# A change to a kernel

A Trainium2 kernel in Tile. Each change is traced through the code before it is run; then its result is given, and at the end why.

## The kernel

This version passes the check below.

~~~python
from contextlib import ExitStack
import concourse.bass as bass
import concourse.tile as tile
from concourse import mybir
from concourse.masks import make_identity
from concourse._compat import with_exitstack
F32 = mybir.dt.float32
I32 = mybir.dt.int32
AF = mybir.ActivationFunctionType
ALU = mybir.AluOpType
AX = mybir.AxisListType
P = 128
@with_exitstack
def kernel_body(
    ctx: ExitStack,
    tc: tile.TileContext,
    xT: bass.AP,
    ids0: bass.AP,
    ids1: bass.AP,
    a0: bass.AP,
    b0: bass.AP,
    w: bass.AP,
    wr: bass.AP,
    a1: bass.AP,
    b1: bass.AP,
    outT: bass.AP,
):
    nc = tc.nc
    D, NT = xT.shape
    O = outT.shape[0]
    NC = D // P
    NO = O // P
    E = wr.shape[2]
    R = P // E
    NB = ids1.shape[1]
    SEQ = NT // NB
    TB = 512
    NBLK = NT // TB
    NSUP = NBLK // 2
    BPB = TB // SEQ
    RANK = P // BPB
    NJ = TB // P
    HC = NC // 2
    HO = O // 2
    CG = 32
    NG = P // CG
    GT = TB // NG
    LANG_BIAS = 5.0
    SCALING = 2.0
    const = ctx.enter_context(tc.tile_pool(name="const", bufs=1))
    xpool = ctx.enter_context(tc.tile_pool(name="x", bufs=4))
    gpool = ctx.enter_context(tc.tile_pool(name="gather", bufs=2))
    one = ctx.enter_context(tc.tile_pool(name="one", bufs=1))
    small = ctx.enter_context(tc.tile_pool(name="small", bufs=2))
    hpool = ctx.enter_context(tc.tile_pool(name="hg", bufs=2))
    opool = ctx.enter_context(tc.tile_pool(name="o", bufs=2))
    ps_l = ctx.enter_context(tc.tile_pool(name="ps_l", bufs=4, space=bass.MemoryType.PSUM))
    ps_a = ctx.enter_context(tc.tile_pool(name="ps_a", bufs=2, space=bass.MemoryType.PSUM))
    ps_b = ctx.enter_context(tc.tile_pool(name="ps_b", bufs=2, space=bass.MemoryType.PSUM))
    ids_sb = const.tile([P, NBLK], I32, name="ids_sb")
    nc.sync.dma_start(ids_sb, ids0)
    pcol = const.tile([P, 1], I32, name="pcol")
    nc.gpsimd.iota(pcol, pattern=[[0, 1]], base=0, channel_multiplier=1)
    rcol_i = const.tile([P, 1], I32, name="rcol_i")
    nc.vector.tensor_scalar(rcol_i, pcol, RANK - 1, None, ALU.bitwise_and)
    rcol = const.tile([P, 1], F32, name="rcol")
    nc.vector.tensor_copy(rcol, rcol_i)
    idx = const.tile([P, NBLK], I32, name="idx")
    nc.vector.tensor_scalar(idx, ids_sb, float(RANK), rcol, ALU.mult, ALU.add)
    ga_t, gb_t, x_t = {}, {}, {}
    def gather(k):
        gb_t[k] = one.tile([P, D], F32, tag="gb", name=f"gb_{k}")
        nc.gpsimd.indirect_dma_start(
            out=gb_t[k],
            out_offset=None,
            in_=b0,
            in_offset=bass.IndirectOffsetOnAxis(ap=idx[:, k : k + 1], axis=0),
        )
        ga_t[k] = gpool.tile([P, D], F32, tag="ga", name=f"ga_{k}")
        nc.gpsimd.indirect_dma_start(
            out=ga_t[k],
            out_offset=None,
            in_=a0,
            in_offset=bass.IndirectOffsetOnAxis(ap=idx[:, k : k + 1], axis=0),
        )
    def load(k):
        x_t[k] = xpool.tile([P, NC, TB], F32, tag="x", name=f"x_{k}")
        h = NC // 2
        for i in range(2):
            nc.sync.dma_start(
                x_t[k][:, i * h : (i + 1) * h, :],
                xT[i * h * P : (i + 1) * h * P, k * TB : (k + 1) * TB].rearrange(
                    "(c p) t -> p c t", p=P
                ),
            )
    gather(0)
    load(0)
    gather(1)
    ids1_sb = const.tile([E, NB], I32, name="ids1_sb")
    nc.sync.dma_start(ids1_sb, ids1)
    wr_c = const.tile([P, NC, E], F32, name="wr_c")
    nc.sync.dma_start(wr_c, wr)
    a1_sb = const.tile([P, NC, P], F32, name="a1_sb")
    nc.sync.dma_start(a1_sb, a1)
    load(1)
    a_q = {}
    b1_sb = const.tile([P, O], F32, name="b1_sb")
    for i, j in ((1, 0), (1, 1), (0, 0), (0, 1)):
        a_q[i, j] = const.tile([P, HC, HO], F32, name=f"w_{i}{j}")
        nc.sync.dma_start(
            a_q[i, j], w[:, j * HC : (j + 1) * HC, i * HO : (i + 1) * HO]
        )
    nc.sync.dma_start(b1_sb, b1)
    ident = const.tile([P, P], F32, name="ident")
    make_identity(nc, ident)
    half_i = const.tile([P, 1], I32, name="half_i")
    nc.vector.tensor_scalar(half_i, pcol, RANK, None, ALU.bitwise_and)
    half = const.tile([P, 1], F32, name="half")
    nc.vector.tensor_copy(half, half_i)
    mask = const.tile([P, GT], F32, name="mask")
    nc.gpsimd.memset(mask[:, :SEQ], 0.0)
    nc.gpsimd.memset(mask[:, SEQ:], float(RANK))
    nc.vector.tensor_scalar(mask, mask, half, None, ALU.is_equal)
    wr_sb = const.tile([P, NC, CG], F32, name="wr_sb")
    nc.gpsimd.memset(wr_sb, 0.0)
    nc.gpsimd.tensor_copy(wr_sb[:, :, :E], wr_c)
    sel = const.tile([P, E], F32, name="sel")
    nc.gpsimd.memset(sel, 0.0)
    for gi in range(NG):
        nc.gpsimd.tensor_copy(
            sel[gi * CG : gi * CG + E, :], ident[gi * CG : gi * CG + E, gi * CG : gi * CG + E]
        )
    order_i = const.tile([P, NJ, E], I32, name="order_i")
    nc.gpsimd.iota(order_i, pattern=[[0, NJ], [-1, E]], base=E, channel_multiplier=0)
    order = const.tile([P, NJ, E], F32, name="order")
    nc.vector.tensor_copy(order, order_i)
    ecol = const.tile([E, 1], F32, name="ecol")
    nc.vector.tensor_copy(ecol, pcol[:E, :])
    lang = const.tile([E, NB], F32, name="lang")
    nc.vector.tensor_copy(lang, ids1_sb)
    bias = const.tile([P, NB], F32, name="bias")
    nc.gpsimd.memset(bias, 0.0)
    nc.vector.tensor_scalar(bias[:E, :], lang, ecol, LANG_BIAS, ALU.is_equal, ALU.mult)
    s_q = {n: const.tile([P, HC, HO], F32, name=f"s_{n}") for n in (1, 2, 4)}
    def weight_sums():
        for c in range(HC):
            nc.vector.tensor_tensor(s_q[1][:, c], a_q[1, 0][:, c], a_q[1, 1][:, c], ALU.add)
            nc.vector.tensor_tensor(a_q[1, 0][:, c], a_q[0, 0][:, c], a_q[1, 0][:, c], ALU.subtract)
            nc.vector.tensor_tensor(s_q[2][:, c], s_q[1][:, c], a_q[0, 0][:, c], ALU.subtract)
            nc.vector.tensor_tensor(s_q[4][:, c], a_q[0, 1][:, c], s_q[2][:, c], ALU.subtract)
        s_q[3] = a_q[1, 0]
    def first_of_max(logits, k, n):
        m = small.tile([P, NJ], F32, tag=f"m{n}", name=f"m{n}_{k}")
        nc.vector.tensor_reduce(m, logits, AX.X, ALU.max)
        c = small.tile([P, NJ, E], F32, tag=f"c{n}", name=f"c{n}_{k}")
        nc.vector.tensor_tensor(
            c, logits, m.unsqueeze(2).to_broadcast([P, NJ, E]), ALU.is_equal
        )
        nc.vector.tensor_tensor(c, c, order, ALU.mult)
        f = small.tile([P, NJ], F32, tag=f"f{n}", name=f"f{n}_{k}")
        nc.vector.tensor_reduce(f, c, AX.X, ALU.max)
        s = small.tile([P, NJ, E], F32, tag=f"s{n}", name=f"s{n}_{k}")
        nc.vector.tensor_tensor(s, c, f.unsqueeze(2).to_broadcast([P, NJ, E]), ALU.is_equal)
        return m, s
    def gates(k, lt):
        pl = ps_l.tile([P, NJ, E], F32, tag="l", name=f"pl_{k}")
        for j in range(NJ):
            nc.tensor.matmul(
                pl[:, j, :], lt[:, j * P : (j + 1) * P], sel, start=True, stop=True
            )
        l1 = small.tile([P, NJ, E], F32, tag="l1", name=f"l1_{k}")
        nc.vector.tensor_copy(l1, pl)
        m1, s1 = first_of_max(l1, k, 1)
        l2 = small.tile([P, NJ, E], F32, tag="l2", name=f"l2_{k}")
        nc.vector.scalar_tensor_tensor(l2, s1, -3.0e38, l1, ALU.mult, ALU.add)
        m2, s2 = first_of_max(l2, k, 2)
        d = small.tile([P, NJ], F32, tag="d", name=f"d_{k}")
        nc.vector.tensor_tensor(d, m2, m1, ALU.subtract)
        ex = small.tile([P, NJ], F32, tag="ex", name=f"ex_{k}")
        nc.scalar.activation(ex, d, AF.Exp)
        den = small.tile([P, NJ], F32, tag="den", name=f"den_{k}")
        nc.vector.tensor_scalar(den, ex, 1.0, None, ALU.add)
        w1 = small.tile([P, NJ], F32, tag="w1", name=f"w1_{k}")
        nc.vector.reciprocal(w1, den)
        nc.vector.tensor_scalar(w1, w1, SCALING, None, ALU.mult)
        w2 = small.tile([P, NJ], F32, tag="w2", name=f"w2_{k}")
        nc.vector.tensor_tensor(w2, ex, w1, ALU.mult)
        nc.vector.tensor_tensor(s1, s1, w1.unsqueeze(2).to_broadcast([P, NJ, E]), ALU.mult)
        nc.vector.tensor_tensor(s2, s2, w2.unsqueeze(2).to_broadcast([P, NJ, E]), ALU.mult)
        nc.vector.tensor_tensor(s1, s1, s2, ALU.add)
        g = one.tile([P, NJ * E, R], F32, tag="g", name=f"g_{k}")
        nc.vector.tensor_copy(
            g,
            s1.rearrange("p j e -> p (j e)").unsqueeze(2).to_broadcast([P, NJ * E, R]),
        )
        return g.rearrange("p (j e) r -> p j (e r)", j=NJ)
    hg_t, dhg_t = {}, {}
    def low_rank(k):
        st = {}
        per = TB // P
        def turn(g):
            def piece():
                if g == 0:
                    st["bt"] = one.tile([P, NC, P], F32, tag="bt", name=f"bt_{k}")
                pt = ps_l.tile([P, per, P], F32, tag="l", name=f"pt_{k}_{g}")
                for c in range(per):
                    cc = g * per + c
                    nc.tensor.transpose(pt[:, c, :], gb_t[k][:, cc * P : (cc + 1) * P], ident)
                nc.scalar.copy(st["bt"][:, g * per : (g + 1) * per, :], pt)
            return piece
        def project():
            pb = ps_l.tile([P, GT], F32, tag="l", name=f"pb_{k}")
            for c in range(NC):
                for gi in range(NG):
                    strip = slice(gi * CG, (gi + 1) * CG)
                    nc.tensor.matmul(
                        pb[strip, :],
                        st["bt"][:, c, strip],
                        x_t[k][:, c, gi * GT : (gi + 1) * GT],
                        start=(c == 0),
                        stop=(c == NC - 1),
                        tile_position=(0, gi * CG),
                    )
            st["bx"] = one.tile([P, GT], F32, tag="bx", name=f"bx_{k}")
            nc.vector.tensor_tensor(st["bx"], pb, mask, ALU.mult)
        def adapt(c0, n):
            def piece():
                px = [
                    ps_l.tile([P, n, GT], F32, tag="l", name=f"px_{k}_{c0}_{gi}")
                    for gi in range(NG)
                ]
                for c in range(n):
                    cc = c0 + c
                    for gi in range(NG):
                        strip = slice(gi * CG, (gi + 1) * CG)
                        nc.tensor.matmul(
                            px[gi][:, c, :],
                            ga_t[k][strip, cc * P : (cc + 1) * P],
                            st["bx"][strip, :],
                            start=True,
                            stop=True,
                            tile_position=(gi * CG, 0),
                        )
                for gi in range(NG):
                    xs = x_t[k][:, c0 : c0 + n, gi * GT : (gi + 1) * GT]
                    nc.vector.tensor_tensor(xs, px[gi], xs, ALU.add)
            return piece
        def route():
            plt = ps_l.tile([P, TB], F32, tag="l", name=f"plt_{k}")
            for c in range(NC):
                gi = c % NG
                nc.tensor.matmul(
                    plt[gi * CG : (gi + 1) * CG, :],
                    wr_sb[:, c, :],
                    x_t[k][:, c, :],
                    start=(c < NG),
                    stop=(c >= NC - NG),
                    tile_position=(0, gi * CG),
                )
            st["lt"] = one.tile([P, TB], F32, tag="lt", name=f"lt_{k}")
            nc.vector.tensor_tensor(
                st["lt"].rearrange("e (b s) -> e b s", b=BPB),
                plt.rearrange("e (b s) -> e b s", b=BPB),
                bias[:, k * BPB : (k + 1) * BPB].unsqueeze(2).to_broadcast([P, BPB, SEQ]),
                ALU.add,
            )
        def experts():
            ph = ps_l.tile([P, TB], F32, tag="l", name=f"ph_{k}")
            for c in range(NC):
                nc.tensor.matmul(
                    ph, a1_sb[:, c, :], x_t[k][:, c, :], start=(c == 0), stop=(c == NC - 1)
                )
            st["h"] = one.tile([P, TB], F32, tag="h", name=f"h_{k}")
            nc.scalar.copy(st["h"], ph)
        def gate():
            st["g"] = gates(k, st["lt"])
        def weigh():
            pg = ps_l.tile([P, NJ, P], F32, tag="l", name=f"pg_{k}")
            for j in range(NJ):
                nc.tensor.transpose(pg[:, j, :], st["g"][:, j, :], ident)
            hg_t[k] = hpool.tile([P, TB], F32, tag=f"hg{k % 2}", name=f"hg_{k}")
            nc.vector.tensor_tensor(
                hg_t[k], pg.rearrange("p j t -> p (j t)"), st["h"], ALU.mult
            )
            if k % 2 == 1:
                dhg_t[k // 2] = hpool.tile([P, TB], F32, tag="dhg", name=f"dhg_{k}")
                nc.vector.tensor_tensor(dhg_t[k // 2], hg_t[k - 1], hg_t[k], ALU.subtract)
        return (
            [turn(g) for g in range(NC // per)]
            + [project]
            + [adapt(c, per) for c in range(0, NC, per)]
            + [route, experts, gate, weigh]
        )
    def low_rank_pair(s):
        p0, p1 = low_rank(2 * s), low_rank(2 * s + 1)
        return (
            p0[:4] + p1[:2] + [p0[4], p1[2], p0[5], p1[3], p0[6], p0[7], p1[4]]
            + [p1[5], p1[6], p0[8], p1[7], p1[8]]
        )
    t_q = {n: one.tile([P, HC, TB], F32, name=f"t_{n}") for n in (2, 3, 4)}
    def token_sums(s):
        xa, xb = x_t[2 * s], x_t[2 * s + 1]
        t_q[1] = xb[:, :HC]
        for n, u, v in (
            (3, xb[:, HC:], xb[:, :HC]),
            (1, xb[:, :HC], xa[:, :HC]),
            (2, xb[:, HC:], t_q[1]),
            (4, xa[:, HC:], t_q[2]),
        ):
            for c in range(HC):
                nc.vector.tensor_tensor(t_q[n][:, c], u[:, c], v[:, c], ALU.subtract)
    def products(s, pieces):
        ka, kb = 2 * s, 2 * s + 1
        xa, xb = x_t[ka], x_t[kb]
        todo = list(pieces)
        n_slots = NO // 2 * 7
        done = [0, 0]
        def filler():
            done[0] += 1
            while done[1] < len(todo) * done[0] // n_slots:
                todo[done[1]]()
                done[1] += 1
        def product(ps, sw, tx, i, start, last=None):
            n = HC + (last is not None)
            for c in range(HC):
                nc.tensor.matmul(
                    ps,
                    sw[:, c, i * P : (i + 1) * P],
                    tx[:, c, :],
                    start=(start and c == 0),
                    stop=(c == n - 1),
                    skip_group_check=True,
                )
            if last is not None:
                o, hx = last
                nc.tensor.matmul(
                    ps, b1_sb[:, o * P : (o + 1) * P], hx, start=False, stop=True,
                    skip_group_check=True,
                )
            filler()
        def store(t, o, k):
            nc.sync.dma_start(outT[o * P : (o + 1) * P, k * TB : (k + 1) * TB], t)
        def out_tile(n, i):
            pool = opool if n < 3 else one
            return pool.tile([P, TB], F32, tag=f"o{n}", name=f"o{n}_{s}_{i}")
        for i0 in range(0, NO // 2, 2):
            pair = (i0, i0 + 1)
            a, b, u1, u2 = {}, {}, {}, {}
            for i in pair:
                a[i] = ps_a.tile([P, TB], F32, tag="a", name=f"pa_{s}_{i}")
                product(a[i], a_q[0, 0], xa[:, :HC], i, True)
                u1[i] = out_tile(1, i)
                nc.vector.tensor_tensor(u1[i], a[i], xa[:, i], ALU.add)
                c = ps_b.tile([P, TB], F32, tag="b", name=f"pc_{s}_{i}")
                product(c, a_q[0, 1], xa[:, HC:], i, True, (i, hg_t[ka]))
                nc.vector.tensor_tensor(u1[i], c, u1[i], ALU.add)
                store(u1[i], i, ka)
            for i in pair:
                product(a[i], s_q[2], t_q[2], i, False)
                u2[i] = out_tile(2, i)
                nc.vector.tensor_tensor(u2[i], a[i], xa[:, HC + i], ALU.add)
            for i in pair:
                b[i] = ps_b.tile([P, TB], F32, tag="b", name=f"pb_{s}_{i}")
                product(b[i], s_q[3], t_q[3], i, True, (NO // 2 + i, hg_t[kb]))
            for i in pair:
                product(a[i], s_q[1], t_q[1], i, False)
                u4 = out_tile(4, i)
                nc.vector.tensor_tensor(u4, a[i], xb[:, HC + i], ALU.add)
                nc.vector.tensor_tensor(u4, b[i], u4, ALU.add)
                store(u4, NO // 2 + i, kb)
            for i in pair:
                product(a[i], s_q[4], xb[:, HC:], i, False, (i, hg_t[kb]))
                u3 = out_tile(3, i)
                nc.vector.tensor_tensor(u3, a[i], t_q[1][:, i], ALU.add)
                nc.vector.tensor_tensor(u3, u3, xa[:, i], ALU.add)
                store(u3, i, kb)
            for i in pair:
                product(b[i], a_q[1, 1], t_q[4], i, False, (NO // 2 + i, dhg_t[s]))
                nc.vector.tensor_tensor(u2[i], b[i], u2[i], ALU.add)
                store(u2[i], NO // 2 + i, ka)
    first = low_rank_pair(0)
    for n, piece in enumerate(first):
        piece()
        if n == len(first) // 2:
            weight_sums()
    for s in range(NSUP):
        token_sums(s)
        pieces = []
        if s + 1 < NSUP:
            for k in (2 * s + 2, 2 * s + 3):
                gather(k)
                load(k)
            pieces = low_rank_pair(s + 1)
        products(s, pieces)
def kernel(x, itok_B_4_50, itok_B_0_7, L0_cond_A, L0_cond_B, L1_cond_W, L1_cond_Wr, L1_cond_A, L1_cond_B):
    import numpy as np
    import concourse.bacc as bacc
    from concourse.bass_utils import run_bass_kernel_spmd
    NB, SEQ, D = x.shape
    NT = NB * SEQ
    NA, _, RANK = L0_cond_A.shape
    O = L1_cond_W.shape[0]
    E, R, _ = L1_cond_A.shape
    NC = D // P
    BPB = 512 // SEQ
    NBLK = NB // BPB
    def d_major(a):
        return a.reshape(a.shape[0], NC, P).transpose(2, 1, 0)
    laid = {
        "xT": np.asarray(x).reshape(NT, D).transpose(1, 0),
        "ids0": np.broadcast_to(
            np.asarray(itok_B_4_50).reshape(NBLK, BPB).transpose(1, 0).reshape(BPB, 1, NBLK),
            (BPB, RANK, NBLK),
        ).reshape(P, NBLK),
        "ids1": np.broadcast_to(np.asarray(itok_B_0_7).reshape(1, NB), (E, NB)),
        "a0": np.asarray(L0_cond_A).transpose(0, 2, 1).reshape(NA * RANK, D),
        "b0": np.asarray(L0_cond_B).reshape(NA * RANK, D),
        "w": d_major(np.asarray(L1_cond_W)),
        "wr": d_major(np.asarray(L1_cond_Wr)),
        "a1": d_major(np.asarray(L1_cond_A).reshape(E * R, D)),
        "b1": np.asarray(L1_cond_B).transpose(0, 2, 1).reshape(E * R, O),
    }
    nc = bacc.Bacc("TRN2", target_bir_lowering=False, num_devices=1)
    arrays, args = {}, []
    for name, a in laid.items():
        a = np.ascontiguousarray(a)
        arrays[f"in_{name}"] = a
        args.append(
            nc.dram_tensor(f"in_{name}", a.shape, mybir.dt.from_np(a.dtype), kind="ExternalInput").ap()
        )
    args.append(nc.dram_tensor("out_T", (O, NT), F32, kind="ExternalOutput").ap())
    with tile.TileContext(nc) as tc:
        kernel_body(tc, *args)
    r = run_bass_kernel_spmd(nc, [arrays], core_ids=[0])
    return np.ascontiguousarray(r.results[0]["out_T"].transpose(1, 0)).reshape(NB, SEQ, O)
~~~

## The check

Each version is built for the chip and then run in the instruction-level simulator with its race detector on. The run must end, and the outputs must be finite and agree with the reference within bounds. A version can fail by a data race, a semaphore race, a deadlock, NaN or inf, wrong values, a read of memory that it has not written, or a refusal by the build. The simulator fills memory that was never written with NaN and refuses most reads of bytes that still belong to an earlier tile. Tile gives a tile its slot at its first write; tiles of one tag take their slots in the order in which the code first writes them, while other ready work may be reordered; a deadlock over slots is found when the kernel is built.

## Change 1, to the kernel above

~~~diff
--- before.py
+++ after.py
@@ -68,8 +68,9 @@
     idx = const.tile([P, NBLK], I32, name="idx")
     nc.vector.tensor_scalar(idx, ids_sb, float(RANK), rcol, ALU.mult, ALU.add)
     ga_t, gb_t, x_t = {}, {}, {}
+    pin = tc.keep_in_program_order
     def gather(k):
-        gb_t[k] = one.tile([P, D], F32, tag="gb", name=f"gb_{k}")
+        gb_t[k] = gpool.tile([P, D], F32, tag="gb", name=f"gb_{k}")
         nc.gpsimd.indirect_dma_start(
             out=gb_t[k],
             out_offset=None,
@@ -96,13 +97,14 @@
     gather(0)
     load(0)
     gather(1)
+    load(1)
     ids1_sb = const.tile([E, NB], I32, name="ids1_sb")
     nc.sync.dma_start(ids1_sb, ids1)
-    wr_c = const.tile([P, NC, E], F32, name="wr_c")
-    nc.sync.dma_start(wr_c, wr)
+    wr_sb = const.tile([P, NC, CG], F32, name="wr_sb")
+    nc.gpsimd.memset(wr_sb, 0.0)
+    nc.sync.dma_start(wr_sb[:, :, :E], wr)
     a1_sb = const.tile([P, NC, P], F32, name="a1_sb")
     nc.sync.dma_start(a1_sb, a1)
-    load(1)
     a_q = {}
     b1_sb = const.tile([P, O], F32, name="b1_sb")
     for i, j in ((1, 0), (1, 1), (0, 0), (0, 1)):
@@ -121,9 +123,6 @@
     nc.gpsimd.memset(mask[:, :SEQ], 0.0)
     nc.gpsimd.memset(mask[:, SEQ:], float(RANK))
     nc.vector.tensor_scalar(mask, mask, half, None, ALU.is_equal)
-    wr_sb = const.tile([P, NC, CG], F32, name="wr_sb")
-    nc.gpsimd.memset(wr_sb, 0.0)
-    nc.gpsimd.tensor_copy(wr_sb[:, :, :E], wr_c)
     sel = const.tile([P, E], F32, name="sel")
     nc.gpsimd.memset(sel, 0.0)
     for gi in range(NG):
@@ -165,9 +164,9 @@
     def gates(k, lt):
         pl = ps_l.tile([P, NJ, E], F32, tag="l", name=f"pl_{k}")
         for j in range(NJ):
-            nc.tensor.matmul(
+            pin(nc.tensor.matmul(
                 pl[:, j, :], lt[:, j * P : (j + 1) * P], sel, start=True, stop=True
-            )
+            ))
         l1 = small.tile([P, NJ, E], F32, tag="l1", name=f"l1_{k}")
         nc.vector.tensor_copy(l1, pl)
         m1, s1 = first_of_max(l1, k, 1)
@@ -205,7 +204,7 @@
                 pt = ps_l.tile([P, per, P], F32, tag="l", name=f"pt_{k}_{g}")
                 for c in range(per):
                     cc = g * per + c
-                    nc.tensor.transpose(pt[:, c, :], gb_t[k][:, cc * P : (cc + 1) * P], ident)
+                    pin(nc.tensor.transpose(pt[:, c, :], gb_t[k][:, cc * P : (cc + 1) * P], ident))
                 nc.scalar.copy(st["bt"][:, g * per : (g + 1) * per, :], pt)
             return piece
         def project():
@@ -213,14 +212,14 @@
             for c in range(NC):
                 for gi in range(NG):
                     strip = slice(gi * CG, (gi + 1) * CG)
-                    nc.tensor.matmul(
+                    pin(nc.tensor.matmul(
                         pb[strip, :],
                         st["bt"][:, c, strip],
                         x_t[k][:, c, gi * GT : (gi + 1) * GT],
                         start=(c == 0),
                         stop=(c == NC - 1),
                         tile_position=(0, gi * CG),
-                    )
+                    ))
             st["bx"] = one.tile([P, GT], F32, tag="bx", name=f"bx_{k}")
             nc.vector.tensor_tensor(st["bx"], pb, mask, ALU.mult)
         def adapt(c0, n):
@@ -233,14 +232,14 @@
                     cc = c0 + c
                     for gi in range(NG):
                         strip = slice(gi * CG, (gi + 1) * CG)
-                        nc.tensor.matmul(
+                        pin(nc.tensor.matmul(
                             px[gi][:, c, :],
                             ga_t[k][strip, cc * P : (cc + 1) * P],
                             st["bx"][strip, :],
                             start=True,
                             stop=True,
                             tile_position=(gi * CG, 0),
-                        )
+                        ))
                 for gi in range(NG):
                     xs = x_t[k][:, c0 : c0 + n, gi * GT : (gi + 1) * GT]
                     nc.vector.tensor_tensor(xs, px[gi], xs, ALU.add)
@@ -249,14 +248,14 @@
             plt = ps_l.tile([P, TB], F32, tag="l", name=f"plt_{k}")
             for c in range(NC):
                 gi = c % NG
-                nc.tensor.matmul(
+                pin(nc.tensor.matmul(
                     plt[gi * CG : (gi + 1) * CG, :],
                     wr_sb[:, c, :],
                     x_t[k][:, c, :],
                     start=(c < NG),
                     stop=(c >= NC - NG),
                     tile_position=(0, gi * CG),
-                )
+                ))
             st["lt"] = one.tile([P, TB], F32, tag="lt", name=f"lt_{k}")
             nc.vector.tensor_tensor(
                 st["lt"].rearrange("e (b s) -> e b s", b=BPB),
@@ -267,9 +266,9 @@
         def experts():
             ph = ps_l.tile([P, TB], F32, tag="l", name=f"ph_{k}")
             for c in range(NC):
-                nc.tensor.matmul(
+                pin(nc.tensor.matmul(
                     ph, a1_sb[:, c, :], x_t[k][:, c, :], start=(c == 0), stop=(c == NC - 1)
-                )
+                ))
             st["h"] = one.tile([P, TB], F32, tag="h", name=f"h_{k}")
             nc.scalar.copy(st["h"], ph)
         def gate():
@@ -277,7 +276,7 @@
         def weigh():
             pg = ps_l.tile([P, NJ, P], F32, tag="l", name=f"pg_{k}")
             for j in range(NJ):
-                nc.tensor.transpose(pg[:, j, :], st["g"][:, j, :], ident)
+                pin(nc.tensor.transpose(pg[:, j, :], st["g"][:, j, :], ident))
             hg_t[k] = hpool.tile([P, TB], F32, tag=f"hg{k % 2}", name=f"hg_{k}")
             nc.vector.tensor_tensor(
                 hg_t[k], pg.rearrange("p j t -> p (j t)"), st["h"], ALU.mult
@@ -323,20 +322,20 @@
         def product(ps, sw, tx, i, start, last=None):
             n = HC + (last is not None)
             for c in range(HC):
-                nc.tensor.matmul(
+                pin(nc.tensor.matmul(
                     ps,
                     sw[:, c, i * P : (i + 1) * P],
                     tx[:, c, :],
                     start=(start and c == 0),
                     stop=(c == n - 1),
                     skip_group_check=True,
-                )
+                ))
             if last is not None:
                 o, hx = last
-                nc.tensor.matmul(
+                pin(nc.tensor.matmul(
                     ps, b1_sb[:, o * P : (o + 1) * P], hx, start=False, stop=True,
                     skip_group_check=True,
-                )
+                ))
             filler()
         def store(t, o, k):
             nc.sync.dma_start(outT[o * P : (o + 1) * P, k * TB : (k + 1) * TB], t)
@@ -378,11 +377,12 @@
                 product(b[i], a_q[1, 1], t_q[4], i, False, (NO // 2 + i, dhg_t[s]))
                 nc.vector.tensor_tensor(u2[i], b[i], u2[i], ALU.add)
                 store(u2[i], NO // 2 + i, ka)
-    first = low_rank_pair(0)
-    for n, piece in enumerate(first):
+    p0, p1 = low_rank(0), low_rank(1)
+    for piece in p0[:4] + p1[:3] + [p0[4], p1[3], p0[5], p0[6], p1[4], p0[7], p1[5], p1[6]]:
         piece()
-        if n == len(first) // 2:
-            weight_sums()
+    weight_sums()
+    for piece in [p0[8], p1[7]]:
+        piece()
     for s in range(NSUP):
         token_sums(s)
         pieces = []
@@ -391,6 +391,10 @@
                 gather(k)
                 load(k)
             pieces = low_rank_pair(s + 1)
+        else:
+            pieces = []
+        if s == 0:
+            pieces = [p1[8]] + pieces
         products(s, pieces)
 def kernel(x, itok_B_4_50, itok_B_0_7, L0_cond_A, L0_cond_B, L1_cond_W, L1_cond_Wr, L1_cond_A, L1_cond_B):
     import numpy as np
~~~

### Trace

1. Hunks in order.
 - `pin = tc.keep_in_program_order`: a new name, wrapped around every listed PE matmul and transpose.
 - `gb` moves from pool `one` (1 slot) to `gpool` (2 slots).
 - `load(1)` moves ahead of `ids1`, `wr` and `a1`.
 - `wr_c` goes; `wr_sb` is memset and then filled by DMA on `[:, :, :E]`.
 - Pins in `gates`, `turn`, `project`, `adapt`, `route`, `experts`, `weigh` and `product` touch the order of writes into tags "l", "a" and "b".
 - The first pair's piece order changes: `p0[:4] + p1[:3] + [p0[4], p1[3], ...]`.
 - `weight_sums()` follows the list, then `p0[8], p1[7]`; `p1[8]` goes into `products(0, ...)`.

2. Sizes. The list `p0[:4] ... p0[8]` means 9 pieces, and a low-rank set has 2*(NC/4)+5 pieces, so NC=8 and D=1024. `xa[:, HC + i]` for i below NO/2 suggests NO=8. The mask (one `SEQ` split within GT=128) suggests SEQ=64, BPB=8, RANK=16. NG=4. Pieces: 0 and 1 turn, 2 project, 3 and 4 adapt, 5 route, 6 experts, 7 gate, 8 weigh.

3. SBUF space, since `gb` adds 4096 bytes per partition. Taking E=8, R=16, NB=32: x 65536; ga and gb 16384; `one` is bt 4096, bx 512, lt/h/g 6144, t_q 24576, o3/o4 4096, in all 39424; hg0/hg1/dhg 12288; o1/o2 8192; a_q 32768; s_q 24576; b1 4096; a1 4096; ident and mask 1024; wr_sb 1024. Sum: 209408. Small constants: about 930. `small`: six 128-byte tags and nine of 32 bytes, doubled, 2112. Total about 212450. The Trainium skill's SBUF page gives 224 KiB less 16 KiB, i.e. 212992. It fits, by a few hundred bytes at most. The exact E and NB are not printed, and neither is what `make_identity` allocates, so a small doubt stays.

4. `wr_sb`: do the DMA and the memset race? Both write the same tile, memset on GpSimd first and then `nc.sync.dma_start(wr_sb[:, :, :E], wr)`. Tile tracks the WAW and places the wait. Columns E..31 are zero from the memset and columns 0..E-1 come from `wr`. `route` reads the whole tile afterwards. Shapes are [P, NC, E] on both sides and both are F32. Closed.

5. `load(1)` earlier: x has 4 slots, x_0 and x_1 take two. No reader depends on its place among the constants. Closed.

6. Does `p1[8]` come in time inside `products(0)`? With NSUP of at least 2, todo holds 1+18=19 and n_slots=4*7=28. After product 1: 19//28=0. After product 2: 38//28=1, so `weigh` for k=1 runs and sets `hg_t[1]` and `dhg_t[0]`. The first use, `(NO // 2 + i, hg_t[kb])`, is evaluated for product 7, after six products. `dhg_t[s]` comes later still. `token_sums(0)` overwrites x_1 in place, yet `weigh` reads only g and h. With NSUP=1 the key would be missing, but the loop's prefetching indicates more than one superblock.

7. Now the one-slot tags under the new first order: p0[0..3], p1[0], p1[1], p1[2], p0[4], p1[3], p0[5], p0[6], p1[4], p0[7], p1[5], p1[6], p0[8], p1[7].
 - bt: bt_0 is last read in p0[2], bt_1 first written in p1[0]. Good.
 - lt: lt_0 is read in p0[7], lt_1 written in p1[5]. Good.
 - h: h_0 is read in p0[8], but h_1 is written in p1[6], earlier. The ACT copy of ph_1 must wait for p0[8]. Meanwhile ph_1 holds one "l" slot; pg_0 needs just one of the other three, and PE can issue its transposes. It resolves.
 - g: g_0 is read in p0[8], g_1 written in p1[7]. Good.
 - bx: bx_0 is written in p0[2] and read in p0[3] and p0[4]. bx_1 is written in p1[2], which now stands before p0[4]. Can that wait be met?

8. Follow bx. `st["bx"] = one.tile([P, GT], F32, tag="bx", ...)` has one slot. The write of bx_1, `tensor_tensor(st["bx"], pb, mask, ALU.mult)`, needs bx_0 released, so it needs every matmul of p0[4] that reads `st["bx"][strip, :]`. Until then pb_1 is unread and keeps its slot of tag "l". `ps_l` has bufs=4.

9. p0[4] is `adapt(4, 4)`: four px tiles, each [P, 4, 128] F32 = 2048 bytes, all tag "l". Its loop is c outer, gi inner. Earlier "l" tiles (p0[3]'s px, pt_1_0, pt_1_1) are evacuated and released, so three slots are free beside pb_1. Run: c=0, gi=0 takes one; gi=1 the second; gi=2 the third; gi=3, the first write of px[3], finds none.

10. What could free one?
 - pb_1: needs bx_1's write, which needs bx_0 released, which needs the px[3] matmuls themselves.
 - px[0..2]: each needs its matmuls for c=1..3 and then the VectorE add. Those matmuls stand after px[3]'s c=0 matmul in the code, and `pin(...)` holds them in that order.
 So PE waits for a slot, VectorE waits for bx_0, and bx_0 waits for PE. The cycle is closed.

11. Did the former order escape it? It had `p1[:2] + [p0[4], p1[2], ...]`: all readers of bx_0 came before project 1, so pb_1 was not yet holding a slot. Later superblocks still use `low_rank_pair` in that order and are not affected.

12. Other pins: in `products`, tag "a" has 2 slots for the pair; "b" has 2, with pc_i evacuated before b[i]. The fillers' "l" tiles live in their own pool. In steady state h_1 against h_0 resolves as in step 7. Nothing further.

13. Weighing. The cycle pb_1 / bx_0 / px[3] lies in the straight-line prologue and rests on printed slot counts 1 and 4 and on pinned order. It occurs on every schedule that respects the pins. The SBUF total is tight but appears to fit. The forecast is that the build finds a slot deadlock at the second adapt piece of block 0.

Verdict before the run: it deadlocks (chance of passing: 5 in 100).

### Result

The version deadlocked.

~~~text
DeadlockException: Deadlock detected!
Tile ga_2_535 (needed by I-538, InstDMACopy from kernel.py::81) is waiting for a slot of tag 'ga' of pool 'gather' (bufs=2); all of that tag's slots are held by ga_0_99, ga_1_110.
Tile gb_4_1120 (needed by I-1123, InstDMACopy from kernel.py::74) is waiting for a slot of tag 'gb' of pool 'gather' (bufs=2); all of that tag's slots are held by gb_2_531, gb_3_542.
Tile bx_1_288 (needed by I-289, InstTensorTensor from kernel.py::224) is waiting for a slot of tag 'bx' of pool 'one' (bufs=1); all of that tag's slots are held by bx_0_216.
Tile px_0_4_3_293 (needed by I-297, InstMatmult from kernel.py::235) is waiting for a slot of tag 'l' of pool 'ps_l' (bufs=4); all of that tag's slots are held by pb_1_255, px_0_4_0_290, px_0_4_1_291, px_0_4_2_292.
Tile x_4_1128 (needed by I-1129, InstDMACopy from kernel.py::91) is waiting for a slot of tag 'x' of pool 'x' (bufs=4); all of that tag's slots are held by x_0_103, x_1_114, x_2_539, x_3_550.
If the tiles on a line above must be live at the same time, raise bufs= for their tag or give some of them another tag.
  line 436, in kernel: with tile.TileContext(nc) as tc:
~~~

## Trying a fix

Step 10 found this cycle: bx_1_288 waits on bx_0_216 (bufs=1), while px_0_4_3_293 waits behind pb_1_255 and three px tiles (bufs=4). The repair must put `p0[4]` before `p1[2]`; a second bx slot costs 512 bytes, which step 3's margin may lack.

~~~diff
--- before.py
+++ after.py
@@ -379,5 +379,5 @@
                 store(u2[i], NO // 2 + i, ka)
     p0, p1 = low_rank(0), low_rank(1)
-    for piece in p0[:4] + p1[:3] + [p0[4], p1[3], p0[5], p0[6], p1[4], p0[7], p1[5], p1[6]]:
+    for piece in p0[:4] + p1[:2] + [p0[4], p1[2], p1[3], p0[5], p0[6], p1[4], p0[7], p1[5], p1[6]]:
         piece()
     weight_sums()
~~~

With `p0[4]` ahead of `p1[2]`, all readers of bx_0 are issued before pb_1 takes a slot, so px_0_4_3 can have the fourth one. The waits on bt, lt, h and g still point to earlier pinned work or leave a free "l" slot. No space is added. The risks left are the narrow SBUF total and a fault in `products` that the stopped build never reached; both seem small. Chance of passing: 88 in 100.

The patched version passed the check.

The pass confirms that the order of `p0[4]` and `p1[2]` was the fault; the patched version was not run on a chip. The patch cures the fault for the check and gives up only the early place of `p1[2]`. "The repair must put `p0[4]` before `p1[2]`" is too strong: a second bx slot would break the cycle too, if it fits; no run tried that. The pins and the changes to `gb` and `wr_sb` were run only together.

## Why change 1 failed

A piece that waits for a one-slot tile while its PSUM tile is still unread keeps its PSUM slot, so the one-slot tile's last reader, pinned behind it, has to manage with the slots left. The rule comes from the slot counts in the code and from the message. Before the change `low_rank_pair(0)` protected these lines: it ran `p0[4]` ahead of `p1[2]`, as it still does for later superblocks.

On a chip. The build stops while the instructions are being ordered, so no program exists and nothing reaches a chip.

The trace in hindsight. The forecast was right, by the right cause, in steps 8 to 10.

Step 6 is false in "`weigh` reads only g and h": for k=1 it also reads `hg_t[k - 1]` and `ident`. Neither is touched by `token_sums`, so the conclusion stands. Its doubt about NSUP is settled by the message, which asks for x_4.

The sum in step 3 recounts to 209408 bytes. Its doubt whether the tiles fit is settled, since the patched version has the same tiles and builds; the exact E and NB are still not printed. Step 7's claim that the h wait resolves is also settled: the patched version still puts `p1[6]` before `p0[8]`. Step 2 inferred its shapes from the code; px_0_4_3 fits its NC and NG and says nothing of the others.

To carry over. When work is reordered under a pinned order, check for each tag that the last reader of the tile whose slot is to be reused comes before the new tile's writer. Otherwise, if that writer is not itself pinned ahead of work that the reader needs, count the slots of other tags that the waiting producer holds against those the reader still needs.
